# A change to a kernel

A Trainium2 kernel in Tile. Each change is traced through the code before it is run; then its result is given, and at the end why.

## The inputs

From the reference program:

~~~python
kernel_name = 'mk_conv_seq_d2_conv_nchw256_6d8f5b'
~~~

The reference program's inputs, by name, type and shape:

~~~text
x: float32 [4, 256, 64, 64]
L0_conv_wq: float32 [32, 256]
L0_conv_bq: float32 [32]
L0_conv_wk: float32 [32, 256]
L0_conv_bk: float32 [32]
L0_conv_wv: float32 [256, 256]
L0_conv_bv: float32 [256]
L0_conv_gamma: float32 [1]
L1_conv_gn1_w: float32 [256]
L1_conv_gn1_b: float32 [256]
L1_conv_f_w: float32 [96, 256]
L1_conv_f_b: float32 [96]
L1_conv_v_w: float32 [96, 256]
L1_conv_v_b: float32 [96]
L1_conv_proj_w: float32 [256, 96]
L1_conv_proj_b: float32 [256]
L1_conv_sim_alpha: float32 []
L1_conv_sim_beta: float32 []
L1_conv_ls1: float32 [256]
L1_conv_gn2_w: float32 [256]
L1_conv_gn2_b: float32 [256]
L1_conv_mlp_w1: float32 [1024, 256]
L1_conv_mlp_b1: float32 [1024]
L1_conv_mlp_w2: float32 [256, 1024]
L1_conv_mlp_b2: float32 [256]
L1_conv_ls2: float32 [256]
L1_conv_dw_w: float32 [256]
L1_conv_dw_g: float32 [256]
L1_conv_dw_b: float32 [256]
L1_conv_dw_m: float32 [256]
L1_conv_dw_v: float32 [256]
L1_conv_pw_w: float32 [256, 256]
L1_conv_pw_g: float32 [256]
L1_conv_pw_b: float32 [256]
L1_conv_pw_m: float32 [256]
L1_conv_pw_v: float32 [256]
~~~

## The kernel

This version passes the check below. Parts that the changes do not touch are left out, as marked.

~~~python
from contextlib import ExitStack
import concourse.bass as bass
import concourse.tile as tile
from concourse import mybir
from concourse.masks import make_identity
from concourse._compat import with_exitstack
F32 = mybir.dt.float32
AF = mybir.ActivationFunctionType
ALU = mybir.AluOpType
AX = mybir.AxisListType
P = 128
B, C, H, W = 4, 256, 64, 64
N = H * W
KC = C // P
NB = 512
NBLK = N // NB
XT = 1024
D = 32
HEADS, HD = 4, 24
ED = HEADS * HD
HID = 4 * C
GN_EPS = 1e-5
BN_EPS = 1e-3
L2_EPS = 1e-12
RG, GRP = 4, N // NB
LEAD, SLOTS = 10, 10
PC = [
# ... lines 28 to 30 left out
PV = {"b1": 0, "f_b": 8, "bq": 9, "bk": 10, "alpha": 11, "beta": 12, "gamma": 13}
NPV = 14
K_H4, K_H64, K_BD, K_POOL = 0, 4, 68, 164
NK = 676
# ... lines 35 to 52 left out
):
    nc = tc.nc
    PSUM = bass.MemoryType.PSUM
    const = ctx.enter_context(tc.tile_pool(name="const", bufs=1))
    big = ctx.enter_context(tc.tile_pool(name="big", bufs=1))
    spool = ctx.enter_context(tc.tile_pool(name="spool", bufs=N // XT + SLOTS))
    swap = ctx.enter_context(tc.tile_pool(name="swap", bufs=1))
    work = ctx.enter_context(tc.tile_pool(name="work", bufs=2))
    small = ctx.enter_context(tc.tile_pool(name="small", bufs=2))
    ps_s = ctx.enter_context(tc.tile_pool(name="ps_s", bufs=2, space=PSUM))
    ps_a = ctx.enter_context(tc.tile_pool(name="ps_a", bufs=1, space=PSUM))
    ps_m = ctx.enter_context(tc.tile_pool(name="ps_m", bufs=2, space=PSUM))
    dram = ctx.enter_context(tc.tile_pool(name="dram", bufs=2, space=bass.MemoryType.DRAM))
    def everywhere(dst, rows, name):
        d = dram.tile([NB], F32, tag="row", name=f"row_{name}")
        nc.sync.dma_start(out=d.rearrange("(a b) -> a b", b=D), in_=rows)
        nc.sync.dma_start(out=dst, in_=d.partition_broadcast(P))
    def load_x(b, t):
        xb = x[b].rearrange("(k p) h w -> p k (h w)", p=P)
        xt = spool.tile([P, KC, XT], F32, tag="s", name=f"x_{b}_{t}")
        for k in range(KC):
            nc.sync.dma_start(out=xt[:, k, :], in_=xb[:, k, t * XT : (t + 1) * XT])
        return xt
    def loaded(name, ap, shape):
        t = const.tile(shape, F32, name=name)
        nc.sync.dma_start(out=t, in_=ap)
        return t
    wqk_s = const.tile([P, KC, 2, D], F32, name="wqk_s")
# ... lines 81 to 83 left out
    bqk_s = const.tile([P, 2], F32, name="bqk_s")
# ... lines 85 to 90 left out
    gbv = const.tile([P, KC], F32, name="gbv")
# ... lines 92 to 95 left out
    pool_w = const.tile([P, 8, 32], F32, name="pool_w")
# ... lines 97 to 101 left out
    def load_mix(b):
        own_w["mix"] = swap.tile([P, KC, 2, 2 * ED + 32], F32, tag="mix", name=f"mix_{b}")
        for f in range(2):
            nc.sync.dma_start(
                out=own_w["mix"][:, :, f, 16 : 16 + 2 * ED],
                in_=wfv.rearrange("(k p) m -> p k m", p=P),
            )
    load_mix("first")
    fvb = const.tile([P, 2 * ED], F32, name="fvb")
    nc.sync.dma_start(out=fvb[:, ED:], in_=v_b.partition_broadcast(P))
    wproj_s = const.tile([ED + 1, C], F32, name="wproj_s")
# ... lines 113 to 116 left out
    ident = const.tile([P, P], F32, name="ident")
    make_identity(nc, ident)
    ones = const.tile([P, P], F32, name="ones")
    nc.gpsimd.memset(ones, 1.0)
    avg = const.tile([P, P], F32, name="avg")
    nc.gpsimd.memset(avg, 1.0 / P)
    left = const.tile([P, P], F32, name="left")
    nc.vector.tensor_tensor(left, ident, avg, ALU.subtract)
    rank = const.tile([P, 4], F32, name="rank")
    for m in range(4):
        nc.gpsimd.memset(rank[:, m : m + 1], 4.0 - m)
    def par(name, k=None):
        i = PC.index(name)
        return pc_s[:, :, i] if k is None else pc_s[:, k, i : i + 1]
    def pvc(name, p=P, off=0):
        i = PV[name] + off
        return pv_s[:p, i : i + 1]
    def rsqrt(dst, src, eps, meanwhile=lambda: None):
        nc.vector.tensor_scalar(dst, src, eps, None, ALU.add)
        nc.scalar.activation(dst, dst, AF.Sqrt)
        meanwhile()
        nc.vector.reciprocal(dst, dst)
    dw_d = const.tile([P, KC], F32, name="dw_d")
    dw_e = const.tile([P, KC], F32, name="dw_e")
    pw_s = const.tile([P, KC], F32, name="pw_s")
    pw_e = const.tile([P, KC], F32, name="pw_e")
    lsb1 = const.tile([P, KC], F32, name="lsb1")
    ab = const.tile([P, 2], F32, name="ab")
    wf_t = const.tile([ED, C], F32, name="wf_t")
    fb_w = pv_s[:ED, PV["f_b"] : PV["f_b"] + 1].to_broadcast([ED, P])
    def load_mlp(b):
        w1_s = own_w["w1"] = swap.tile([P, KC, HID], F32, tag="w1", name=f"w1_{b}")
        w2_s = own_w["w2"] = swap.tile([P, HID // P, C], F32, tag="w2", name=f"w2_{b}")
        nc.sync.dma_start(out=w1_s, in_=w1.rearrange("(k p) m -> p k m", p=P))
        nc.sync.dma_start(out=w2_s, in_=w2.rearrange("(k p) m -> p k m", p=P))
        own_w["q"] = [
            w1_s[:, k, h * HID // 2 : (h + 1) * HID // 2] for k in range(KC) for h in range(2)
        ]
    def turn_mlp():
        _, w_cd, _, w_d = own_w["q"]
        nc.gpsimd.tensor_tensor(w_cd, w_cd, w_d, ALU.add)
        nc.gpsimd.tensor_scalar(w_d, w_d, -1.0, None, ALU.mult)
    def derived():
# ... lines 160 to 168 left out
        nc.vector.tensor_tensor(lsb1, par("ls2"), par("mlp_b2"), ALU.mult)
# ... lines 170 to 173 left out
        tps = ps_m.tile([P, NB], F32, tag="m", name="wf_p")
# ... lines 175 to 181 left out
    gab = const.tile([P, 2 * KC], F32, name="gab")
    probe = const.tile([P, 1], F32, name="probe")
    nc.gpsimd.memset(probe, 1.0)
    def table(f):
        nc.scalar.activation(probe, probe, f)
    def group_norm(b, which, stats, fill, meanwhile=lambda: None):
        nm = f"{which}_{b}"
        mv = small.tile([P, 2], F32, tag="mv", name=f"mv_{nm}")
        nc.vector.bn_aggr(mv, stats.rearrange("p i s -> p (i s)"))
        ps1 = ps_a.tile([P, NB], F32, tag="a0", name=f"gnm_{nm}")
        nc.tensor.matmul(ps1[:, 0:1], left, mv[:, 0:1], start=True, stop=True)
        nc.tensor.matmul(ps1[:, 1:2], avg, mv[:, 0:1], start=True, stop=True)
        fill(1)
        dv = small.tile([P, 2], F32, tag="dv", name=f"dv_{nm}")
        nc.vector.tensor_copy(dv, ps1[:, 0:2])
        nc.vector.scalar_tensor_tensor(
            mv[:, 1:2], dv[:, 0:1], dv[:, 0:1], mv[:, 1:2], ALU.mult, ALU.add
        )
        nc.vector.tensor_scalar(dv[:, 1:2], dv[:, 1:2], -1.0, None, ALU.mult)
        ps2 = ps_a.tile([P, NB], F32, tag="a1", name=f"gnv_{nm}")
        nc.tensor.matmul(ps2[:, 0:1], avg, mv[:, 1:2], start=True, stop=True)
        rstd = small.tile([P, 1], F32, tag="rstd", name=f"rstd_{nm}")
        rsqrt(rstd, ps2[:, 0:1], GN_EPS, meanwhile)
        fill(3 if which == "gn1" else 1)
        if which == "gn2":
            table(AF.Gelu_apprx_tanh)
        ga = small.tile([P, KC], F32, tag="ga", name=f"ga_{nm}")
        gb = small.tile([P, KC], F32, tag="gb", name=f"gb_{nm}")
        nc.vector.tensor_scalar(ga, par(f"{which}_w"), rstd, None, ALU.mult)
        nc.vector.scalar_tensor_tensor(gb, ga, dv[:, 1:2], par(f"{which}_b"), ALU.mult, ALU.add)
        return ga, gb
    def block(tiles, k, nb):
        o = (nb % 2) * NB
        return tiles[nb // 2][:, k, o : o + NB]
    class Parts:
        pass
    def attention(b, xs):
        own = {}
        stats = small.tile([P, 2 * NBLK, 6], F32, tag="stats", name=f"st1_{b}")
        cells = small.tile([P, KC, NBLK, 4], F32, tag="cells", name=f"cells_{b}")
        qs, slots, mxs, accs, tops, rdens, ts = {}, {}, {}, {}, {}, {}, {}
        def k_half(i):
            if i == 0:
                own["k"] = big.tile([P, GRP, P], F32, tag="k", name=f"k_{b}")
            ps = ps_m.tile([P, 2, 2, P], F32, tag="m", name=f"kp_{b}_{i}")
# ... lines 227 to 243 left out
        def v_half(i):
            if i == 0:
                own["v"] = big.tile([P, N // P, C], F32, tag="v", name=f"v_{b}")
            if i % 2 == 0:
                vps[0] = ps_m.tile([P, 2, C], F32, tag="m", name=f"vp_{b}_{i // 2}")
# ... lines 249 to 259 left out
        def v_pair(i):
            v_half(2 * i)
            v_half(2 * i + 1)
        def q_four(i):
            ps = ps_m.tile([P, NB], F32, tag="m", name=f"qp_{b}_{i}")
# ... lines 265 to 273 left out
            own["q"] = work.tile([P, NB], F32, tag="q4", bufs=1, name=f"q4_{b}_{i}")
            nc.scalar.activation(own["q"], ps, AF.Identity, bias=bqk_s[:, 0:1])
        def q_block(nb, dma=nc.scalar):
            qs[nb] = work.tile([P, NB], F32, tag="q", name=f"q_{b}_{nb}")
            r = nb % 4
            for g in range(RG):
                dma.dma_start(
                    out=qs[nb][g * D : (g + 1) * D], in_=own["q"][r * D : (r + 1) * D]
                )
        def score(u, hooks=None, later=None):
            nb, g = divmod(u, GRP)
            q_s, k_s = qs[nb], own["k"]
            pool, tag = (swap, "w1") if u % (SLOTS + 1) == SLOTS else (spool, "s")
            s = slots[u] = pool.tile([P, RG, NB], F32, tag=tag, name=f"s_{b}_{u}")
            halves = [
                ps_s.tile([P, 2, NB], F32, tag="s", name=f"sc_{b}_{u}_{h}") for h in range(2)
            ]
            for r in range(RG):
                rows = slice(r * D, (r + 1) * D)
                nc.tensor.matmul(
                    halves[r // 2][:, r % 2, :], k_s[rows, g, :], q_s[rows, :], start=True, stop=True
                )
            if g == 0:
                tops[nb] = work.tile([P, 2, NB], F32, tag="top", bufs=1, name=f"top_{b}_{nb}")
            top = tops[nb]
            if hooks is not None:
                nc.scalar.copy(s[:, 0:2, :], halves[0])
                hooks.append(lambda: nc.scalar.copy(s[:, 2:4, :], halves[1]))
                for h in range(1 if g == 0 else 0, 2):
                    for i in range(2):
                        later.append(
                            lambda h=h, i=i: nc.vector.tensor_tensor(
                                top[:, i], s[:, i] if g == 0 else top[:, i], s[:, 2 * h + i], ALU.max
                            )
                        )
                return
            nc.scalar.copy(s[:, 0:2, :], halves[0])
            if g == 0:
                nc.vector.tensor_tensor(top, halves[1], s[:, 0:2, :], ALU.max)
            else:
                nc.vector.tensor_tensor(top, halves[1], top, ALU.max)
            nc.scalar.copy(s[:, 2:4, :], halves[1])
            if g:
                nc.vector.tensor_tensor(top, halves[0], top, ALU.max)
        def fold(nb):
            top = tops[nb]
            nc.vector.tensor_tensor(top[:, 0], top[:, 0], top[:, 1], ALU.max)
        def across(nb, tag="w2"):
            top = tops.pop(nb)
            tp = ps_m.tile([P, 4, P], F32, tag="m", name=f"tt_{b}_{nb}")
            for j in range(4):
                nc.tensor.transpose(tp[:, j, :], top[:, 0, j * P : (j + 1) * P], ident)
            mx = small.tile([P, 4], F32, tag="mx", name=f"mx_{b}_{nb}")
            nc.vector.tensor_reduce(mx, tp, AX.X, ALU.max)
            dg = work.tile([P, 4, P], F32, tag=tag, bufs=1, name=f"dg_{b}_{nb}")
            nc.vector.tensor_tensor(
                dg,
                ident.unsqueeze(1).to_broadcast([P, 4, P]),
                mx.unsqueeze(2).to_broadcast([P, 4, P]),
                ALU.mult,
            )
            return dg
        def spare():
            if "w2" not in own:
                own["w2"] = swap.tile([P, 7, P], F32, tag="w2", name=f"few_{b}")
                nc.gpsimd.memset(own["w2"][:, :3], 0.0)
            return own["w2"]
        def reduced(src, flipped, low, op):
            nc.vector.transpose(flipped, src)
# ... lines 343 to 346 left out
            for r in range(4):
                nc.vector.tensor_copy(four[:, r], low[r * D : (r + 1) * D, :16])
            one = low[:D, 3 * D : 4 * D]
            nc.vector.tensor_reduce(
                one[:, :16], low[:D, D : D + 64].rearrange("p (r c) -> p c r", r=4), AX.X, op
            )
            return one
        def rows(one, low, dst, name):
            nc.vector.transpose(low[:D, :D], one)
            everywhere(dst, low[:16, :D], name)
        def highest(nb):
            top = tops.pop(nb)
            low = spare()[:, nb % 2]
            one = reduced(top[:, 0], top[:, 1], low, ALU.max)
            mb = work.tile([P, NB], F32, tag="w2", bufs=1, name=f"mr_{b}_{nb}")
            rows(one, low, mb, f"mx_{b}_{nb}")
            return mb
        def known(nb, mb):
            mxs[nb] = ps_m.tile([P, NB], F32, tag="m", name=f"mb_{b}_{nb}")
            nc.scalar.copy(mxs[nb], mb)
        def spread(nb, dg):
            mxs[nb] = ps_m.tile([P, NB], F32, tag="m", name=f"mb_{b}_{nb}")
            nc.tensor.matmul(
                mxs[nb], ones, dg.rearrange("p j n -> p (j n)"), start=True, stop=True
            )
        def exps(u):
            nb, g = divmod(u, GRP)
            s = slots[u]
            if g == 0:
                accs[nb] = work.tile([P, 2, NB], F32, tag="acc", bufs=1, name=f"acc_{b}_{nb}")
            acc = accs[nb]
            for h in range(2):
                sh = s[:, 2 * h : 2 * h + 2, :]
                nc.vector.tensor_tensor(
                    sh, sh, mxs[nb].unsqueeze(1).to_broadcast([P, 2, NB]), ALU.subtract
                )
                nc.scalar.activation(sh, sh, AF.Exp)
            if g == 0:
                nc.gpsimd.tensor_tensor(acc, s[:, 0:2], s[:, 2:4], ALU.add)
            else:
                for h in range(2):
                    nc.gpsimd.tensor_tensor(acc, acc, s[:, 2 * h : 2 * h + 2], ALU.add)
        def weigh(u, av, quarter):
            g = u % GRP
            for c in range(KC):
                nc.tensor.matmul(
                    av[c],
                    own["v"][:, RG * g + quarter, c * P : (c + 1) * P],
                    slots[u][:, quarter, :],
                    start=(g == 0 and quarter == 0),
                    stop=(g == GRP - 1 and quarter == RG - 1),
                )
        def gather(nb):
            acc = accs.pop(nb)
            rdens[nb] = work.tile([P, NB], F32, tag="rden", bufs=1, name=f"rden_{b}_{nb}")
            nc.gpsimd.tensor_tensor(rdens[nb], acc[:, 0], acc[:, 1], ALU.add)
        def clear(nb, av):
            ts[nb] = work.tile([P, KC, NB], F32, tag="t", bufs=1, name=f"t_{b}_{nb}")
            nc.scalar.activation(ts[nb][:, 0], av[0], AF.Identity, scale=pvc("gamma"))
            nc.vector.tensor_scalar(ts[nb][:, 1], av[1], pvc("gamma"), None, ALU.mult)
        def total(nb):
            few = spare()
            low = few[:, 2]
            flipped = few[:, 3:].rearrange("p a n -> p (a n)")
            one = reduced(rdens[nb], flipped, low, ALU.add)
            nc.vector.reciprocal(one[:, :16], one[:, :16])
            rows(one, low, rdens[nb], f"rd_{b}_{nb}")
        def add(nb):
            t_s, rden = ts.pop(nb), rdens.pop(nb)
            nc.gpsimd.tensor_tensor(
                t_s, t_s, rden.unsqueeze(1).to_broadcast([P, KC, NB]), ALU.mult
            )
            o = (nb % 2) * NB
            yb = xs[nb // 2][:, :, o : o + NB]
            nc.gpsimd.tensor_tensor(yb, yb, t_s, ALU.add)
        def seen(nb):
            for c in range(KC):
                nc.vector.bn_stats(stats[:, 2 * nb + c, :], block(xs, c, nb))
        def pooled(nb):
            o = (nb % 2) * NB
            nc.vector.tensor_reduce(
                cells[:, :, nb, :],
                xs[nb // 2][:, :, o : o + NB].rearrange("p k (h a w) -> p k a h w", h=8, a=4),
                AX.XY,
                ALU.add,
            )
        units = NBLK * GRP
        half = {}
        def alone():
            k_half(0)
# ... lines 437 to 441 left out
            for u in range(GRP):
                if u == RG - 1:
                    k_half(1)
                hooks, maxima = [], []
                score(u, hooks, maxima)
                for f in hooks + maxima:
                    f()
                v_pair(u + 4)
            fold(0)
            for i in range(GRP + 4, GRP + 6):
                v_pair(i)
            half["dg"] = across(0)
            v_pair(GRP + 6)
            spread(0, half["dg"])
            v_pair(GRP + 7)
            exps(0)
            score(GRP)
        def maximum():
            half["dg"] = across(0, "rden")
        def first():
            spread(0, half["dg"])
        at = {(u, 0): u + LEAD for u in range(units - LEAD)}
        if b:
            for i in range(6):
                del at[i, 0]
            at.update({divmod((14 * i + 10) // 5, RG): GRP + i for i in range(8)})
        else:
            for i in range(6):
                del at[i, 0]
            at.update({divmod(3 * i + 2, RG): GRP + 1 + i for i in range(7)})
        def due(u, quarter):
            p = at.get((u, quarter))
            if p is not None:
                score(p)
                if p % GRP == GRP - 1:
                    fold(p // GRP)
        def weighting(ahead, fill, early):
            mb, av = None, None
            biased = {u: (i // KC, i % KC) for i, u in enumerate((3, 4, 5, 6, 20, 28, 36, 44))}
            for u in range(units):
                nb, g = divmod(u, GRP)
                more = nb + 1 < NBLK
                if g == 0:
                    av = [
                        ps_a.tile([P, NB], F32, tag=f"a{c}", name=f"av{c}_{b}_{nb}")
                        for c in range(KC)
                    ]
                if g + 1 < GRP:
                    exps(u + 1)
                else:
                    gather(nb)
                p = u + LEAD
# ... lines 494 to 499 left out
                if p - units > 1:
                    ahead()
                if g == GRP - 1 and more:
                    exps(u + 1)
                weigh(u, av, 0)
# ... lines 505 to 516 left out
                weigh(u, av, 2)
                if g == GRP - 2 and more:
                    known(nb + 1, mb)
                due(u, 3)
                if g == GRP - 3 and more:
                    mb = highest(nb + 1)
                weigh(u, av, 3)
                if u == 1:
                    early()
                if u in biased:
                    t, c = biased[u]
# ... lines 528 to 530 left out
                if u == 2 * GRP + 1:
                    q_four(1)
                if g == 3 and nb + 2 < NBLK:
                    q_block(nb + 2)
                if g == GRP - 1 and more:
                    clear(nb, av)
            nb = NBLK - 1
            table(AF.Sqrt)
            den = ps_m.tile([P, NB], F32, tag="m", name=f"den_{b}_{nb}")
# ... lines 540 to 548 left out
            t_s = work.tile([P, KC, NB], F32, tag="t", bufs=1, name=f"t_{b}_{nb}")
            rec = t_s[:, 1, :P]
            nc.vector.reciprocal(rec, den[:, :P])
            inv = ps_m.tile([P, NB], F32, tag="m", name=f"inv_{b}_{nb}")
            for j in range(4):
                nc.tensor.matmul(
                    inv[:, j * P : (j + 1) * P],
                    ident[:, j * D : j * D + 1].to_broadcast([P, P]),
                    rec,
                    start=True,
                    stop=True,
                )
            rden = rdens[nb]
            nc.scalar.copy(rden, inv)
            fill(6)
            for c in range(KC):
                yb = block(xs, c, nb)
                nc.vector.tensor_tensor(t_s[:, c], av[c], rden, ALU.mult)
                nc.vector.scalar_tensor_tensor(
                    yb, t_s[:, c], pvc("gamma"), yb, ALU.mult, ALU.add
                )
            seen(nb)
            return stats, cells, lambda: pooled(nb)
        parts = Parts()
        parts.xs, parts.alone, parts.weighting = xs, alone, weighting
        parts.score, parts.fold, parts.q_block = score, fold, q_block
        parts.maximum, parts.first, parts.exps = maximum, first, exps
        parts.projections = [lambda i=i: v_half(i) for i in range(N // P)]
        parts.projections[26:26] = [lambda: k_half(0), lambda: q_four(0), lambda: k_half(1)]
        return parts
    h64_q = h64[:ED].rearrange("p (q h m) -> p q h m", q=4, h=HEADS)
    def cluster(b, ys, stats, cells, rest, fill, gelu):
        pool = small.tile([P, KC, 4, 4], F32, tag="pool", bufs=1, name=f"pool_{b}")
        def pooling():
            rest()
            rows = cells.rearrange("p k (r two) a -> p k r two a", two=2)
            nc.vector.tensor_tensor(pool, rows[:, :, :, 0], rows[:, :, :, 1], ALU.add)
            nc.vector.tensor_scalar(pool, pool, 1.0 / 256, None, ALU.mult)
        ga, gb = group_norm(b, "gn1", stats, fill, pooling)
        xns, mix = {}, own_w["mix"]
        def norm(nb):
            xns[nb] = xn = work.tile(
                [P, KC, NB], F32, tag=("t", "acc")[nb % 2], bufs=1, name=f"xn1_{b}_{nb}"
            )
            for k in range(KC):
                dst = xn[:, k, :].rearrange("p (f h w) -> p f h w", f=2, h=8)
                src = block(ys, k, nb).rearrange("p (h f w) -> p f h w", h=8, f=2)
                a, s = ga[:, k : k + 1], gb[:, k : k + 1]
                if nb < 2 and k == 0:
                    nc.vector.tensor_scalar(dst, src, a, s, ALU.mult, ALU.add)
                else:
                    nc.scalar.activation(dst, src, AF.Identity, scale=a, bias=s)
        for k in range(KC):
# ... lines 602 to 604 left out
        pcen = ps_a.tile([P, NB], F32, tag="a0", name=f"pcen_{b}")
# ... lines 606 to 613 left out
        cen = small.tile([P, 2, 2, 2, 2], F32, tag="cen", bufs=1, name=f"cen_{b}")
# ... lines 615 to 623 left out
        scr = work.tile([P, 2 * NB], F32, tag="top", bufs=1, name=f"scr_{b}")
# ... lines 625 to 639 left out
        wc = ps_a.tile([P, 4, 64], F32, tag="a1", name=f"wc_{b}")
        lens = ps_a.tile([P, NB], F32, tag="a0", name=f"len_{b}")
# ... lines 642 to 656 left out
        dot_b = small.tile([P, 64], F32, tag="dotb", bufs=1, name=f"dotb_{b}")
# ... lines 658 to 660 left out
        vf = [
            spool.tile([P, 2, 4, 2 * ED], F32, tag="s", name=f"vf_{b}_{i}") for i in range(4)
        ]
        prns = [small.tile([P, 64], F32, tag="prn", name=f"prn_{b}_{f}") for f in range(2)]
        sgs = [
            work.tile([P, NB // 2], F32, tag=f"w{f}", bufs=1, name=f"sg_{b}_{f}") for f in range(2)
        ]
        sim = spool.tile([P, 8, 4, 32], F32, tag="s", name=f"sim_{b}")
        nc.gpsimd.memset(sim[:, :, :, 16:], 0.0)
        nc.gpsimd.memset(sim[:, :, :, 16:17], 1.0)
        def folded(t):
            return t.rearrange("p (q j s) -> p q j s", q=2, j=8)
        def quad(t):
            return t.rearrange("p (c m) -> p c m", m=4)
        def over_m(t):
            return t.unsqueeze(2).to_broadcast([P, 64, 4])
        def similar(f, meanwhile=lambda: None):
            sg = sgs[f]
            rsqrt(prns[f], prns[f], L2_EPS, meanwhile)
            table(AF.Gelu_apprx_tanh)
            nc.vector.tensor_tensor(quad(sg), quad(sg), over_m(prns[f]), ALU.mult)
            nc.scalar.activation(sg, sg, AF.Tanh, scale=ab[:, 0:1], bias=ab[:, 1:2])
            if f == 0:
                gelu(0)
                table(AF.Sqrt)
        def largest(f):
            sg, o, best = sgs[f], oh[:, f * 256 : (f + 1) * 256], bests[f]
            nc.vector.tensor_scalar(sg, sg, 0.5, 0.5, ALU.mult, ALU.add)
            nc.vector.tensor_reduce(best, quad(sg), AX.X, ALU.max)
            nc.vector.tensor_tensor(quad(o), quad(sg), over_m(best), ALU.is_equal)
            nc.vector.tensor_tensor(
                quad(o), quad(o), rank.unsqueeze(1).to_broadcast([P, 64, 4]), ALU.mult
            )
        def weights(f):
            sg, o, best = sgs[f], oh[:, f * 256 : (f + 1) * 256], bests[f]
            nc.vector.tensor_reduce(best, quad(o), AX.X, ALU.max)
            nc.vector.tensor_tensor(quad(o), quad(o), over_m(best), ALU.is_equal)
            own = slice(2 * f, 2 * f + 2)
            s = sim[:, :, own, :16].rearrange("p j q s -> p q j s")
            nc.vector.tensor_tensor(s, folded(sg), folded(o), ALU.mult)
        later = {6: lambda: similar(0), 7: lambda: (largest(0), weights(0))}
        def heads(nb):
            fh, o = nb // 4, nb % 4
            f = vf[nb // 2][:, nb % 2, :, :ED]
            (nc.gpsimd if nb < NBLK - 1 else nc.vector).tensor_tensor(f, f, f, ALU.mult)
            nc.vector.tensor_reduce(
                prns[fh].rearrange("p (q j h) -> p q j h", q=2, j=8)[:, :, 2 * o : 2 * o + 2],
                f.rearrange("p (g j) (h e) -> p g j h e", g=2, h=HEADS),
                AX.X,
                ALU.add,
            )
        for nb in range(NBLK):
# ... lines 713 to 718 left out
            ps = ps_s.tile([P, 2, 2, C], F32, tag="s", name=f"fv_{b}_{nb}")
# ... lines 720 to 746 left out
        agg_p = ps_a.tile([P, NB], F32, tag="a0", name=f"agg_{b}")
        def summed(w, first):
            for j in range(8):
                for q in range(4):
                    nc.tensor.matmul(
                        agg_p[q * 32 : (q + 1) * 32, :ED],
                        w(j, q),
                        vf[2 * (q // 2) + j // 4][:, (j // 2) % 2, 2 * (q % 2) + j % 2, ED:],
                        start=(first and j == 0),
                        stop=(not first and j == 7),
                    )
# ... lines 758 to 766 left out
        cnt_p = ps_a.tile([P, NB], F32, tag="a1", name=f"cnt_{b}")
# ... lines 768 to 781 left out
        sim_t = work.tile([P, 2, NB], F32, tag="t", bufs=1, name=f"simt_{b}")
        def turned(hb):
            tp = ps_s.tile([P, 2, NB], F32, tag="s", name=f"tp_{b}_{hb}")[:, 0, :]
            for j in range(4):
                nc.tensor.transpose(
                    tp[:, j * P : (j + 1) * P],
                    sim[:, 4 * hb + j].rearrange("p q s -> p (q s)"),
                    ident,
                )
            nc.scalar.copy(sim_t[:, hb], tp)
        turned(0)
        aggt = ps_a.tile([P, NB], F32, tag="a1", name=f"aggt_{b}")
# ... lines 794 to 803 left out
        gp = ps_a.tile([P, NB], F32, tag="a0", name=f"gp_{b}")
# ... lines 805 to 811 left out
        g_s = work.tile([P, C], F32, tag="acc", bufs=1, name=f"g_{b}")
        nc.scalar.copy(g_s, gp[:, :C])
        fill(1)
        stats2 = small.tile([P, 2 * NBLK, 6], F32, tag="stats", name=f"st2_{b}")
        pieces = {}
        def seen(hb, c):
            for q in range(4):
                nc.vector.bn_stats(stats2[:, 4 * q + 2 * hb + c, :], pieces[hb, c, q])
        def products(hb, c, qs):
            if c == 0:
                two = [
                    ps_s.tile([P, 2, NB], F32, tag="s", name=f"op_{b}_{hb}_{c}_{f}")
# ... lines 824 to 826 left out
            else:
                ops = {
                    q: ps_a.tile([P, NB], F32, tag=f"a{q % 2}", name=f"op_{b}_{hb}_{c}_{q}")
# ... lines 830 to 840 left out
            for q in qs:
                y = pieces[hb, c, q] = ys[2 * (q // 2) + hb][:, c, :].rearrange(
                    "p (h f w) -> p f h w", h=16, f=2
                )[:, q % 2]
                if c == 0:
                    nc.vector.scalar_tensor_tensor(
                        y,
                        ops[q].rearrange("p (h w) -> p h w", h=16),
                        par("ls1", c),
                        y,
                        ALU.mult,
                        ALU.add,
                    )
                else:
                    add = work.tile(
                        [P, NB], F32, tag=f"w{(4 * hb + q) % 3}", bufs=1, name=f"cl_{b}_{hb}_{q}"
                    )
                    nc.scalar.activation(add, ops[q], AF.Identity, scale=par("ls1", c))
                    nc.gpsimd.tensor_tensor(
                        y, add.rearrange("p (h w) -> p h w", h=16), y, ALU.add
# ... lines 861 to 874 left out
        fill(5)
        return stats2
    def late_block(b, y, gab):
        nb = NBLK - 1
        ob = out[b].rearrange("(k p) h w -> p k (h w)", p=P)
        held = {}
        def begin():
            held["x"] = spool.tile([P, 2, KC, NB], F32, tag="s", name=f"xl_{b}")
            held["y"] = spool.tile([P, 2, KC, NB], F32, tag="s", name=f"yl_{b}")
# ... lines 884 to 892 left out
            x = held["x"]
            nc.gpsimd.tensor_tensor(x[:, 1, 0], x[:, 0, 0], x[:, 0, 1], ALU.subtract)
        def hidden(j):
            return held["h", j // 4][:, j % 4]
        def first(j, k):
            if k == 0:
                if j % 4 == 0:
                    held["h", j // 4] = spool.tile([P, 4, NB], F32, tag="s", name=f"hl_{b}_{j}")
                held["p"] = ps_m.tile([P, NB], F32, tag="m", name=f"hlp_{b}_{j}")
            x = held["x"]
            nc.tensor.matmul(
                held["p"],
                own_w["w1"][:, k, j * P : (j + 1) * P],
                x[:, 1, 0] if k and j >= 4 else x[:, 0, k],
                start=(k == 0),
                stop=(k == KC - 1),
            )
            if k:
                nc.scalar.activation(hidden(j), held["p"], AF.Identity, bias=pvc("b1", P, j))
        def gelu(i):
            for j in range(4 * i, 4 * i + 4):
                nc.scalar.activation(hidden(j), hidden(j), AF.Gelu_apprx_tanh)
        def second(j, c):
            if j == 0:
                held["a", c] = ps_m.tile([P, NB], F32, tag="m", name=f"mol_{b}_{c}")
            nc.tensor.matmul(
                held["a", c],
                own_w["w2"][:, j, c * P : (c + 1) * P],
                hidden(j),
                start=(j == 0),
                stop=(j == HID // P - 1),
            )
            if j == HID // P - 1:
                t = work.tile([P, NB], F32, tag=f"w{c}", bufs=1, name=f"tl_{b}_{c}")
                nc.scalar.activation(t, held["a", c], AF.Identity, scale=par("ls2", c))
                nc.gpsimd.tensor_tensor(held["y"][:, 0, c], held["y"][:, 0, c], t, ALU.add)
                nc.scalar.activation(
                    held["x"][:, 1, c],
                    held["y"][:, 0, c],
                    AF.Relu,
                    scale=dw_d[:, c : c + 1],
                    bias=dw_e[:, c : c + 1],
                )
        def last(c, k):
            if k == 0:
                held["p"] = ps_m.tile([P, NB], F32, tag="m", name=f"pwl_{b}_{c}")
            x = held["x"]
            nc.tensor.matmul(
                held["p"],
                wpw_s[:, k, c * P : (c + 1) * P],
                x[:, 1, k],
                start=(k == 0),
                stop=(k == KC - 1),
            )
            if k:
                nc.scalar.activation(
                    x[:, 0, c],
                    held["p"],
                    AF.Relu,
                    scale=pw_s[:, c : c + 1],
                    bias=pw_e[:, c : c + 1],
                )
                nc.sync.dma_start(out=ob[:, c, nb * NB : (nb + 1) * NB], in_=x[:, 0, c])
        todo = [lambda j=j, k=k: first(j, k) for j in range(8) for k in range(KC)]
        todo += [lambda j=j, c=c: second(j, c) for j in range(8) for c in range(KC)]
        todo += [lambda: None]
        todo += [lambda c=c, k=k: last(c, k) for c in range(KC) for k in range(KC)]
        return begin, todo, gelu
    def mlp(b, ys, stats2, fill, nxt, blocks):
        W_A, W_CD, W_B, W_D = own_w["q"]
        w2_s = own_w["w2"]
        w_bcd, w_bac, w_abcd = (
            work.tile([P, HID // 2], F32, tag=f"w{i}", bufs=1, name=f"{n}_{b}")
            for i, n in enumerate(("w_bcd", "w_bac", "w_abcd"))
        )
        nc.gpsimd.tensor_tensor(w_abcd, W_CD, W_A, ALU.subtract)
        nc.gpsimd.tensor_tensor(w_bac, w_abcd, W_D, ALU.add)
        nc.gpsimd.tensor_tensor(w_bcd, W_B, w_abcd, ALU.subtract)
        ga, gb = group_norm(b, "gn2", stats2, fill)
        fill(N)
        ob = out[b].rearrange("(k p) h w -> p k (h w)", p=P)
        pairs = {}
        HB = NB // 2
        def norm(nb, eng):
            pairs[nb] = pr = spool.tile([P, 2, KC, NB], F32, tag="s", name=f"xn2_{b}_{nb}")
            def scaled(k):
                nc.vector.tensor_scalar(
                    pr[:, 0, k, :],
                    block(ys, k, nb),
                    ga[:, k : k + 1],
                    gb[:, k : k + 1],
                    ALU.mult,
                    ALU.add,
                )
            e, f, g, h = quarters(pr[:, 0])
            t2, t4, t3, _ = quarters(pr[:, 1])
            scaled(0)
            eng.tensor_tensor(f, f, e, ALU.subtract)
            scaled(1)
            eng.tensor_tensor(t2, h, f, ALU.subtract)
            eng.tensor_tensor(t3, e, t2, ALU.subtract)
            eng.tensor_tensor(t4, t2, g, ALU.subtract)
        def quarters(t):
            return t[:, 0, :HB], t[:, 0, HB:], t[:, 1, :HB], t[:, 1, HB:]
        def last(nb):
            zs = pairs.pop(nb)
            ps = ps_s.tile([P, 2, NB], F32, tag="s", name=f"pw_{b}_{nb}")
            for c in range(KC):
                for k in range(KC):
                    nc.tensor.matmul(
                        ps[:, c, :],
                        wpw_s[:, k, c * P : (c + 1) * P],
                        zs[:, 1, k, :],
                        start=(k == 0),
                        stop=(k == KC - 1),
                    )
            def out_c(c):
                o_s = zs[:, 0, c, :]
                nc.scalar.activation(
                    o_s, ps[:, c, :], AF.Relu, scale=pw_s[:, c : c + 1], bias=pw_e[:, c : c + 1]
                )
                nc.sync.dma_start(out=ob[:, c, nb * NB : (nb + 1) * NB], in_=o_s)
            for c in range(KC):
                hooks.append(lambda c=c: out_c(c))
        norm(0, nc.vector)
        if nxt:
            nxt.q_block(0, nc.sync)
            nxt.q_block(1, nc.sync)
        def product(out, w, j, x):
            nc.tensor.matmul(out, w[:, j * P : (j + 1) * P], x, start=True, stop=True)
        def second(nb, acc, hs, j):
            for i in range(2):
                jj = j + HID // P // 2 * i
                for c in range(KC):
                    yield nc.tensor.matmul(
                        acc[c],
                        w2_s[:, jj, c * P : (c + 1) * P],
                        hs[:, i],
                        start=(j == 0 and i == 0),
                        stop=(j == HID // P // 2 - 1 and i == 1),
                    )
        def first(nb, j, todo):
            e, f, g, h = quarters(pairs[nb][:, 0])
            t2, t4, t3, _ = quarters(pairs[nb][:, 1])
            hs = work.tile([P, 2, NB], F32, tag=("t", "acc")[j % 2], bufs=1, name=f"hs_{b}_{nb}_{j}")
            h1, h2, h3, h4 = quarters(hs)
            u = ps_m.tile([P, NB], F32, tag="m", name=f"hu_{b}_{nb}_{j}")[:, :HB]
            p = ps_m.tile([P, NB], F32, tag="m", name=f"hp_{b}_{nb}_{j}")[:, :HB]
            q = ps_s.tile([P, 2, NB], F32, tag="s", name=f"hq_{b}_{nb}_{j}")[:, 0, :HB]
            act = AF.Gelu_apprx_tanh
            lo, hi = pvc("b1", P, j), pvc("b1", P, j + 4)
            def gelu(dst, src, bias):
                nc.scalar.activation(dst, src, act, bias=bias)
            def mo(n):
                for _ in range(n):
                    next(todo, None)
            def plus(dst, ps, term):
                nc.vector.tensor_tensor(dst, ps, term, ALU.add)
            product(p, W_A, j, e)
            nc.scalar.copy(h1, p)
            product(u, w_abcd, j, t2)
            plus(h2, u, h1)
            hook()
            rest(2 if nb == blocks - 1 and j == 3 else 1)
            mo(1)
            product(q, W_CD, j, f)
            product(u, w_bac, j, t3)
            plus(h3, u, h2)
            product(p, W_B, j, g)
            plus(h4, q, h3)
            plus(h2, q, h2)
            gelu(h4, h4, hi)
            plus(h1, p, h1)
            gelu(h1, h1, lo)
            mo(1)
            product(u, W_D, j, t4)
            plus(h3, u, h3)
            gelu(h3, h3, hi)
            if nb == blocks - 1 and j == 3:
                rest(1)
            mo(1)
            product(q, w_bcd, j, h)
            plus(h2, q, h2)
            gelu(h2, h2, lo)
            rest(1)
            mo(1)
            return hs
        def finish(nb, acc):
            def relu(c):
                nc.scalar.activation(
                    pairs[nb][:, 1, c, :],
                    block(ys, c, nb),
                    AF.Relu,
                    scale=dw_d[:, c : c + 1],
                    bias=dw_e[:, c : c + 1],
                )
            for c in range(KC):
                yb = block(ys, c, nb)
                nc.vector.scalar_tensor_tensor(
                    yb, acc[c], par("ls2", c), yb, ALU.mult, ALU.add
                )
                hooks.append(lambda c=c: relu(c))
        hooks, maxima = [], []
        def hook():
            while hooks:
                hooks.pop(0)()
        def rest(n):
            for _ in range(min(n, len(maxima))):
                maxima.pop(0)()
        acc, todo = None, iter(())
        if blocks == NBLK:
            at = {(u, 2): u for u in range(GRP)}
        else:
            at = {(u, 2): u for u in range(5)} | {(5, 0): 5, (6, 1): 6, (6, 2): 7}
        for nb in range(blocks):
            for j in range(4):
                hs = first(nb, j, todo)
                if j == 0:
                    if nb:
                        finish(nb - 1, acc)
                    acc = [
                        ps_a.tile([P, NB], F32, tag=f"a{c}", name=f"mo{c}_{b}_{nb}")
                        for c in range(KC)
                    ]
                if nxt and (nb, j) in at:
                    nxt.score(at[nb, j], hooks, maxima)
                if j == 1:
                    if nb:
                        last(nb - 1)
                    if nb + 1 < blocks:
                        norm(nb + 1, nc.gpsimd)
                todo = second(nb, acc, hs, j)
        for _ in range(2):
            next(todo)
        if nxt:
            rest(len(maxima))
            nxt.fold(0)
            nxt.maximum()
        table(AF.Exp)
        for _ in todo:
            pass
        if nxt:
            nxt.first()
        finish(blocks - 1, acc)
        hook()
        if nxt:
            nxt.exps(0)
        last(blocks - 1)
        hook()
        if blocks < NBLK:
            y = []
            for k in range(KC):
                y.append(work.tile([P, NB], F32, tag=f"w{k}", bufs=1, name=f"y_{b}_{k}"))
                nc.gpsimd.tensor_copy(y[k], block(ys, k, NBLK - 1))
            nc.gpsimd.tensor_copy(gab[:, :KC], ga)
            nc.gpsimd.tensor_copy(gab[:, KC:], gb)
            return late_block(b, y, gab)
    def filler(todo):
        def fill(n):
            for _ in range(min(n, len(todo))):
                todo.pop(0)()
        return fill
    with tc.manual_schedule():
        here = attention(0, xs0)
        here.alone()
        late = None
        for b in range(B):
            xs1, begun = [], []
            nxt = attention(b + 1, xs1) if b + 1 < B else None
            def ahead():
                if nxt and len(xs1) < N // XT:
                    xs1.append(load_x(b + 1, len(xs1)))
                elif late and not begun:
                    begun.append(begin())
            begin, todo, gelu = late or (None, list(nxt.projections) if nxt else [], lambda i: None)
            fill = filler(todo)
            stats, cells, rest = here.weighting(ahead, fill, (lambda: None) if b else derived)
            stats2 = cluster(b, here.xs, stats, cells, rest, fill, gelu)
            late = mlp(b, here.xs, stats2, fill, nxt, NBLK - (b == B - 2))
            here = nxt
def _laid_out(i):
    import numpy as np
    f = np.float32
    def T(a):
        return np.ascontiguousarray(np.asarray(a).T)
    l0 = {k[len("L0_conv_") :]: np.asarray(v) for k, v in i.items() if k.startswith("L0_conv_")}
    l1 = {k[len("L1_conv_") :]: np.asarray(v) for k, v in i.items() if k.startswith("L1_conv_")}
    wqk = np.zeros((C, 2, P), f)
    pv = np.zeros((P, NPV), f)
    for r in (0, 64):
# ... lines 1183 to 1186 left out
        pv[r + D, PV["bk"]] = 1.0
    pv[:, 0:8] = l1["mlp_b1"].reshape(HID // P, P).T
    pv[:ED, PV["f_b"]] = l1["f_b"]
    pv[:, PV["alpha"]] = l1["sim_alpha"]
# ... lines 1191 to 1193 left out
    head = np.arange(ED) // HD
    h4 = (head[:, None] == np.arange(HEADS)[None, :]).astype(f)
    cst[:ED, K_H4 : K_H4 + HEADS] = h4
    cst[:ED, K_H64 : K_H64 + 64] = np.tile(np.repeat(h4, 4, axis=1), (1, 4))
    cst[:ED, K_BD : K_BD + ED] = head[:, None] == head[None, :]
    pw = (np.arange(P) % 32) // 16
    ph = (np.arange(32) % 8) // 4
    m = 2 * ph[None, :] + pw[:, None]
    pool = (m[:, :, None, None] == np.arange(4)) / f(256)
    cst[:, K_POOL : K_POOL + NB] = np.broadcast_to(pool, (P, 32, HEADS, 4)).reshape(P, NB)
    return {
        "x": np.ascontiguousarray(i["x"]),
        "wqk": wqk,
# ... lines 1207 to 1209 left out
        "w1": T(l1["mlp_w1"]),
        "w2": T(l1["mlp_w2"]),
        "wpw": T(l1["pw_w"]),
        "pc": np.stack([l1[n] for n in PC], axis=1),
# ... lines 1214 to 1218 left out
def kernel(**inputs):
    import concourse.bacc as _bacc
    from concourse.bass_utils import run_bass_kernel_spmd as _run
    nc = _bacc.Bacc("TRN2", target_bir_lowering=False, num_devices=1)
    arrays, args = {}, []
    for name, a in _laid_out(inputs).items():
        arrays[f"in_{name}"] = a
        args.append(
            nc.dram_tensor(f"in_{name}", a.shape, mybir.dt.from_np(a.dtype), kind="ExternalInput").ap()
        )
    args.append(nc.dram_tensor("out_0", (B, C, H, W), F32, kind="ExternalOutput").ap())
    with tile.TileContext(nc) as tc:
        attention_then_cluster_block(tc, *args)
    r = _run(nc, [arrays], core_ids=[0])
    return r.results[0]["out_0"]
~~~

## The check

Each version is built for the chip and then run in the instruction-level simulator with its race detector on. The run must end, and the outputs must be finite and agree with the reference within bounds. A version can fail by a data race, a semaphore race, a deadlock, NaN or inf, wrong values, a read of memory that it has not written, or a refusal by the build. The simulator fills memory that was never written with NaN and refuses most reads of bytes that still belong to an earlier tile. Tile gives a tile its slot at its first write; tiles of one tag take their slots in the order in which the code first writes them, while other ready work may be reordered; a deadlock over slots is found when the kernel is built.

## Change 1, to the kernel above

~~~diff
--- before.py
+++ after.py
@@ -457,7 +457,7 @@
             exps(0)
             score(GRP)
         def maximum():
-            half["dg"] = across(0, "rden")
+            half["dg"] = across(0, "t")
         def first():
             spread(0, half["dg"])
         at = {(u, 0): u + LEAD for u in range(units - LEAD)}
@@ -968,8 +968,18 @@
         nc.gpsimd.tensor_tensor(w_abcd, W_CD, W_A, ALU.subtract)
         nc.gpsimd.tensor_tensor(w_bac, w_abcd, W_D, ALU.add)
         nc.gpsimd.tensor_tensor(w_bcd, W_B, w_abcd, ALU.subtract)
+        h_n = HID // P // 2
+        some = swap.tile([P, 2 * h_n, P], F32, tag="mix", name=f"w2s_{b}")
+        s2_s, w3_s = some[:, :h_n], some[:, h_n:]
+        w7_s = work.tile([P, h_n, P], F32, tag="rden", bufs=1, name=f"w2d_{b}")
+        a11_s, a12_s = w2_s[:, :h_n, :P], w2_s[:, h_n:, :P]
+        a21_s, a22_s = w2_s[:, :h_n, P:], w2_s[:, h_n:, P:]
+        nc.gpsimd.tensor_tensor(w7_s, a21_s, a11_s, ALU.subtract)
         ga, gb = group_norm(b, "gn2", stats2, fill)
         fill(N)
+        nc.gpsimd.tensor_tensor(a21_s, a21_s, a22_s, ALU.subtract)
+        nc.gpsimd.tensor_tensor(s2_s, a21_s, a11_s, ALU.subtract)
+        nc.gpsimd.tensor_tensor(w3_s, s2_s, a12_s, ALU.add)
         ob = out[b].rearrange("(k p) h w -> p k (h w)", p=P)
         pairs = {}
         HB = NB // 2
@@ -1021,61 +1031,97 @@
         def product(out, w, j, x):
             nc.tensor.matmul(out, w[:, j * P : (j + 1) * P], x, start=True, stop=True)
         def second(nb, acc, hs, j):
-            for i in range(2):
+            for i, c in ((0, 0), (1, 0), (1, 1), (0, 1)):
                 jj = j + HID // P // 2 * i
-                for c in range(KC):
-                    yield nc.tensor.matmul(
-                        acc[c],
-                        w2_s[:, jj, c * P : (c + 1) * P],
-                        hs[:, i],
-                        start=(j == 0 and i == 0),
-                        stop=(j == HID // P // 2 - 1 and i == 1),
-                    )
+                yield nc.tensor.matmul(
+                    acc[c],
+                    w2_s[:, jj, c * P : (c + 1) * P],
+                    hs[:, i],
+                    start=(j == 0 and i == c),
+                    stop=(j == HID // P // 2 - 1 and i != c),
+                )
+        def second_by_seven(nb, acc, hs, j):
+            h1, h2, h3, h4 = quarters(hs)
+            one, end = j == 0, j == h_n - 1
+            x, y, z, w = acc
+            def q(bank, half, a, t, start=False, stop=False):
+                return nc.tensor.matmul(
+                    bank[:, half * HB : (half + 1) * HB], a[:, j], t, start=start, stop=stop
+                )
+            yield q(x, 0, a12_s, h3, one)
+            yield q(x, 1, w3_s, h4, stop=end)
+            nc.gpsimd.tensor_tensor(h4, h2, h4, ALU.add)
+            nc.gpsimd.tensor_tensor(h2, h2, h1, ALU.subtract)
+            yield q(y, 0, a11_s, h1, one, end)
+            nc.gpsimd.tensor_tensor(h1, h1, h4, ALU.subtract)
+            nc.gpsimd.tensor_tensor(h3, h1, h3, ALU.add)
+            if end:
+                early(nb, acc)
+            yield q(z, 0, w7_s, h4, one)
+            yield q(z, 1, a21_s, h2, stop=end)
+            yield q(w, 0, s2_s, h1, one)
+            yield q(w, 1, a22_s, h3, stop=end)
+        def early(nb, acc):
+            yb = block(ys, 0, nb)
+            nc.scalar.copy(quarters(pairs[nb][:, 1])[0], acc[1][:, :HB])
+            nc.vector.scalar_tensor_tensor(yb, acc[0], par("ls2", 0), yb, ALU.mult, ALU.add)
         def first(nb, j, todo):
             e, f, g, h = quarters(pairs[nb][:, 0])
             t2, t4, t3, _ = quarters(pairs[nb][:, 1])
             hs = work.tile([P, 2, NB], F32, tag=("t", "acc")[j % 2], bufs=1, name=f"hs_{b}_{nb}_{j}")
             h1, h2, h3, h4 = quarters(hs)
-            u = ps_m.tile([P, NB], F32, tag="m", name=f"hu_{b}_{nb}_{j}")[:, :HB]
-            p = ps_m.tile([P, NB], F32, tag="m", name=f"hp_{b}_{nb}_{j}")[:, :HB]
-            q = ps_s.tile([P, 2, NB], F32, tag="s", name=f"hq_{b}_{nb}_{j}")[:, 0, :HB]
+            ps = ps_s.tile([P, 2, NB], F32, tag="s", name=f"hp_{b}_{nb}_{j}")
+            p, u = ps[:, 0, :HB], ps[:, 1, :HB]
             act = AF.Gelu_apprx_tanh
             lo, hi = pvc("b1", P, j), pvc("b1", P, j + 4)
             def gelu(dst, src, bias):
                 nc.scalar.activation(dst, src, act, bias=bias)
-            def mo(n):
-                for _ in range(n):
+            todo, slots = todo
+            slots = list(slots)
+            def mo():
+                for _ in range(slots.pop(0)):
                     next(todo, None)
             def plus(dst, ps, term):
                 nc.vector.tensor_tensor(dst, ps, term, ALU.add)
+                if drips:
+                    drips.pop(0)()
+            mo()
             product(p, W_A, j, e)
             nc.scalar.copy(h1, p)
             product(u, w_abcd, j, t2)
             plus(h2, u, h1)
             hook()
             rest(2 if nb == blocks - 1 and j == 3 else 1)
-            mo(1)
+            mo()
+            ps = ps_s.tile([P, 2, NB], F32, tag="s", name=f"hq_{b}_{nb}_{j}")
+            q, u = ps[:, 0, :HB], ps[:, 1, :HB]
             product(q, W_CD, j, f)
             product(u, w_bac, j, t3)
             plus(h3, u, h2)
+            ps = ps_s.tile([P, 2, NB], F32, tag="s", name=f"hr_{b}_{nb}_{j}")
+            p, u = ps[:, 0, :HB], ps[:, 1, :HB]
             product(p, W_B, j, g)
             plus(h4, q, h3)
             plus(h2, q, h2)
             gelu(h4, h4, hi)
             plus(h1, p, h1)
             gelu(h1, h1, lo)
-            mo(1)
+            mo()
             product(u, W_D, j, t4)
             plus(h3, u, h3)
             gelu(h3, h3, hi)
+            if j == 1:
+                hook()
             if nb == blocks - 1 and j == 3:
                 rest(1)
-            mo(1)
+            mo()
+            q = ps_s.tile([P, 2, NB], F32, tag="s", name=f"ht_{b}_{nb}_{j}")[:, 0, :HB]
             product(q, w_bcd, j, h)
             plus(h2, q, h2)
             gelu(h2, h2, lo)
             rest(1)
-            mo(1)
+            mo()
+            next(todo, None)
             return hs
         def finish(nb, acc):
             def relu(c):
@@ -1086,20 +1132,47 @@
                     scale=dw_d[:, c : c + 1],
                     bias=dw_e[:, c : c + 1],
                 )
+            if len(acc) == KC:
+                for c in range(KC):
+                    yb = block(ys, c, nb)
+                    nc.vector.scalar_tensor_tensor(
+                        yb, acc[c], par("ls2", c), yb, ALU.mult, ALU.add
+                    )
+                    hooks.append(lambda c=c: relu(c))
+                return
+            _, _, z, w = acc
+            p7, p5, p6, p4 = (t[:, i * HB : (i + 1) * HB] for t in (z, w) for i in range(2))
+            own = pairs[nb][:, 1]
+            d1, d2, d3, d4 = quarters(own)
+            y0, y1 = block(ys, 0, nb), block(ys, 1, nb)
+            y3, y4 = y1[:, :HB], y1[:, HB:]
+            def sum_(dst, ps, term):
+                nc.vector.tensor_tensor(dst, ps, term, ALU.add)
+            def scaled(y, term, c):
+                nc.vector.scalar_tensor_tensor(y, term, par("ls2", c), y, ALU.mult, ALU.add)
+            sum_(d4, p6, d1)
+            sum_(d3, p7, d4)
+            scaled(y3, p4, 1)
+            drips.append(lambda: sum_(d2, p5, d4))
+            drips.append(lambda: scaled(y4, p5, 1))
+            drips.append(lambda: scaled(y0, own[:, 0], 0))
+            drips.append(
+                lambda: scaled(
+                    y1.rearrange("p (x n) -> p x n", x=2),
+                    d3.unsqueeze(1).to_broadcast([P, 2, HB]),
+                    1,
+                )
+            )
             for c in range(KC):
-                yb = block(ys, c, nb)
-                nc.vector.scalar_tensor_tensor(
-                    yb, acc[c], par("ls2", c), yb, ALU.mult, ALU.add
-                )
-                hooks.append(lambda c=c: relu(c))
-        hooks, maxima = [], []
+                drips.append(lambda c=c: hooks.append(lambda: relu(c)))
+        hooks, maxima, drips = [], [], []
         def hook():
             while hooks:
                 hooks.pop(0)()
         def rest(n):
             for _ in range(min(n, len(maxima))):
                 maxima.pop(0)()
-        acc, todo = None, iter(())
+        acc, todo = None, (iter(()), (0,) * 5)
         if blocks == NBLK:
             at = {(u, 2): u for u in range(GRP)}
         else:
@@ -1114,14 +1187,34 @@
                         ps_a.tile([P, NB], F32, tag=f"a{c}", name=f"mo{c}_{b}_{nb}")
                         for c in range(KC)
                     ]
-                if nxt and (nb, j) in at:
+                    if nb < blocks - 1:
+                        acc += [
+                            ps_m.tile([P, NB], F32, tag="m", name=f"mo{c}_{b}_{nb}")
+                            for c in range(2, 4)
+                        ]
+                    else:
+                        nc.sync.dma_start(
+                            out=a21_s,
+                            in_=w2.rearrange("(k p) m -> p k m", p=P)[:, :h_n, P:],
+                        )
+                scored = nxt and (nb, j) in at
+                if scored:
                     nxt.score(at[nb, j], hooks, maxima)
                 if j == 1:
+                    assert not drips
                     if nb:
                         last(nb - 1)
                     if nb + 1 < blocks:
                         norm(nb + 1, nc.gpsimd)
-                todo = second(nb, acc, hs, j)
+                if len(acc) == KC:
+                    todo = second(nb, acc, hs, j), (0, 1, 1, 1, 1)
+                else:
+                    todo = second_by_seven(nb, acc, hs, j), (
+                        (2, 2, 1, 1, 1) if scored else (0, 2, 2, 1, 2)
+                    )
+        todo = todo[0]
+        for _ in range(2):
+            next(todo)
         for _ in range(2):
             next(todo)
         if nxt:
~~~

### Trace

1. The diff in order.
   - `maximum`: the tile `dg` moves from tag "rden" to tag "t" in `work`.
   - `mlp` head: new `some` in swap tag "mix" (8×128×4 = 4096 bytes per partition, against 2×2×224×4 = 3584 for mix), new `w7_s` in "rden", and an in-place change of `a21_s` inside `w2_s`.
   - `second`: matmul order and start/stop flags. New `second_by_seven` has seven half-bank products over four banks. New `early`.
   - `first`: p, u, q leave `ps_m` for `ps_s` (two-bank tiles hp, hq, hr, ht); five `mo()` points; drips; an added `hook()` at j == 1.
   - `finish`: a four-bank form with drips.
   - Main loop: two extra `ps_m` accumulators, or a reload of `a21_s` by DMA in the last block; `scored`; extra `next(todo)`.

2. Are the seven products right? Let h1..h4 be the quarters. x0 = a12·h3, x1 = (a21−a22−a11+a12)·h4, y0 = a11·h1. Then h4←h2+h4, h2←h2−h1, h1←h1−h4, h3←h1+h3. z0 = (a21−a11)·h4, z1 = (a21−a22)·h2, w0 = s2·h1, w1 = a22·h3. Winograd's form with a12, a22, h3, h4 negated gives: Y11 = y0+x0; Y12 = y0+w0+z1+x1; Y21 = y0+w0+z0+w1; Y22 = y0+w0+z0+z1. `finish` forms d1 = y0 (from `early`), d4 = w0+d1, d3 = z0+d4, d2 = z1+d4. It adds (d1, d2) to y0, d3 to both halves of y1, p4 and p5 to their halves. x is added by `early`. All four quarters match.

3. Do the half-bank groups lose sums? At j = 0, `yield q(x, 0, a12_s, h3, one)` starts the bank, and half 1 has no start. The Trainium skill (PSUM) states that a start clears bits over the whole 2 KiB bank and that a later matmul without it overwrites where bits are clear. Half 1 overwrites at j = 0, and both halves add for j = 1..3. z and w do the same, and y has one half. Closed by the matmul order. In `second`, c = 0 runs i = 0,1 and c = 1 runs i = 1,0; `i == c` is first and `i != c` last for both.

4. Weights. `w7_s` is taken before `a21_s` changes. `fill(N)` empties the late block's matmuls, which read `own_w["w2"]`, before the in-place subtraction. In the last block `a21_s` is read again from DRAM; its DMA stands after `first(blocks-1, 0, todo)`, which drains all seven products (0+2+2+1+2 = 7, or 2+2+1+1+1 = 7). a11, a12, a22 are never changed. "some" follows `cluster`'s mix reads; the call that reloads mix is on lines left out. `dg` in "t" comes after the last block's j = 2 hs has been read during j = 3.

5. Drips: six are queued by `finish` at j = 0. `first` at j = 1 calls `plus` seven times, so all six run by the sixth, and `if j == 1: hook()` then runs both relus. `assert not drips` holds, and `last(nb - 1)` reads zs afterwards. `early` writes d1 over t2 of the block whose four passes are over.

6. `ps_m` has two "m" slots, held by z and w. Can z of block nb wait on z of nb−1? Unscored: z0 is in the third `mo`, after the second drip, the last read of old p5. At (5, 0), scored with (2, 2, 1, 1, 1), z0 comes in the second `mo`, when only one drip has run. Old w is already done: `sum_(d4, p6, d1)` and `scaled(y3, p4, 1)` stand in `finish`. Slots come from a free pool, so new z can take old w's slot, and new w (fourth `mo`) comes after the drips. This closes if the free slot is taken.

7. `ps_s` also has bufs=2, tag "s", and is now shared by `first`, `score` and `last`. Ordinary trip: hp, hq, hr (hp read), ht (hq read) fit. Scored trip at j = 2: `score` fills halves 0 and 1; `nc.scalar.copy(s[:, 0:2, :], halves[0])` is written at once, and halves[1] is left to `hooks`. The next hp takes the slot of halves[0]; `hook()` then copies halves[1], and hq takes that. It fits. `last` at j = 1 unscored: pw holds one slot, hp the other, and `hook()` frees pw before hq. It also fits.

8. Do `score` and `last` ever meet? In b = B−2 = 2, blocks = 7 and `at` holds `(6, 1): 6`. At nb = 6, j = 1, with nxt present, `nxt.score(...)` runs first: slots = {halves0, halves1}. halves0 is copied and freed; halves1's copy sits in `hooks`. Then `if nb: last(nb - 1)` writes pw into the freed slot and appends both `out_c` to `hooks`. norm(7) is skipped because 7 < 7 is false. Held: halves1 and pw, both awaiting `hook()`.

9. Next, `first(6, 2, todo)`: acc has two banks, so slots are (0, 1, 1, 1, 1) and the first `mo()` does nothing. `ps = ps_s.tile(... hp ...)` and `product(p, W_A, j, e)` need a third "s" slot. Both releases are in `hook()`, written after `nc.scalar.copy(h1, p)`, `product(u, ...)` and `plus(h2, u, h1)`. The released copies are on ScalarE behind `nc.scalar.copy(h1, p)`, which needs product p, which needs a slot that those copies free: a cycle. In the old code p and u were in `ps_m` and the first `ps_s` tile, q, came after `hook()`, so the same schedule point was safe.

10. Could the hooked copies move ahead of the h1 copy? Their own operands are ready, so a scheduler free to reorder could do it. The program is inside `tc.manual_schedule()`, and the hook lists place ScalarE work by hand, which points to written order per engine. That is the remaining doubt.

11. Operands: each new VectorE instruction has at most one PSUM input, the GpSimd ones only SBUF. These raise no objection.

12. Weighing: arithmetic, flags, weights and drips hold. The one circular wait is on the two `ps_s` slots at (6, 1) of b = 2, met while the slots are given at the build, before any value could be computed. Step 6 is a lesser risk of the same kind. The forecast is a deadlock found at the build; a pass would need ScalarE work to be reordered.

Verdict before the run: it deadlocks (chance of passing: 25 in 100).

### Result

The version deadlocked.

~~~text
DeadlockException: Deadlock detected!
Tile hp_2_6_2_11948 (needed by I-11949, InstMatmult from kernel.py::1032) is waiting for a slot of tag 's' of pool 'ps_s' (bufs=2); all of that tag's slots are held by pw_2_5_11942, sc_3_6_1_11936.
If the tiles on a line above must be live at the same time, raise bufs= for their tag or give some of them another tag.
  line 1323, in kernel: with tile.TileContext(nc) as tc:
~~~

## Trying a fix

Steps 8 and 9 found this fault: `hp_2_6_2` is that third tile, `sc_3_6_1` is `halves[1]`, `pw_2_5` comes from `last(5)`, and bufs=2 leaves no slot. The repair must empty `hooks` before `last(nb - 1)`; no other printed trip joins `score` and `last`.

~~~diff
--- before.py
+++ after.py
@@ -1204,4 +1204,5 @@
                     assert not drips
                     if nb:
+                        hook()
                         last(nb - 1)
                     if nb + 1 < blocks:
~~~

At (6, 1) the added `hook()` copies `halves[1]` out, so only `pw_2_5` stays held; `hp_2_6_2` takes the other slot, and the hook inside `first` frees `pw_2_5` before hq. On other trips the list is already empty. No tile is added. The build had got as far as block 6 of b = 2, so (6, 2), the tail and b = 3 remain untried there, and the values untested; the algebra of step 2 supports a pass. Chance of passing: 83 in 100.

The patched version passed the check.

The pass confirms that this trip no longer deadlocks and that the values hold through batch 3; the patched version was not run on a chip. The patch cures the fault for the check and keeps the whole change. It gives up the deferral of the `halves[1]` copy behind `nc.scalar.copy(h1, p)` on that one trip. The try's "must" was too strict: by the printed code a `hook()` after `last(nb - 1)` and before the next `first` would also copy out `halves[1]`, and `pw_2_5` with it, before `hp_2_6_2` needs a slot.

## Why change 1 failed

The deciding rule is Tile's, given under the check: a tile takes its slot at its first write, so with `bufs=2` a third claimant cannot come before the readers that free a slot. Here those readers were written behind it, and the build kept that order. Before the change p and u lived in `ps_m`, and q, the only "s" write of `first`, came after `hook()`.

On a chip. The build stops while the instructions are being ordered, so no program exists and nothing reaches a chip.

The trace in hindsight. Steps 8 and 9 decided it, and the message bears them out.

Step 1 is wrong on one detail: only p and u leave `ps_m`. In the old code q was already a `ps_s` tile, as step 9 says; the forecast does not rest on this.

The result settles step 10's doubt: the queued copies were not moved ahead of the h1 copy. Until then that point rested on a reading of `tc.manual_schedule()`. Step 4's remark on the reload of mix rested on left-out lines. Step 6's lesser risk did not come about: the patched version keeps those lines and passes, so the two "m" slots sufficed.

To carry over. When a change moves tiles into a tag with few slots and the written order is kept, list at each loop point every tile of that tag whose last reader is still to be written, in a deferred hook list or elsewhere, and check that the next first write of the tag can get a slot without a reader that is written behind it. Here the point was the one trip where `score` and `last` fell together.
